# A change to a kernel

A Trainium2 kernel in raw Bass for eight cores. Each change is traced through the code before it is run; then its result is given, and at the end why.

## The inputs

From the reference program:

~~~python
kernel_name = 'mk_seq_postln_d1_jaxref_1024_abcb57'
def setup_inputs(seed: int = 0):
    np.random.seed(seed)
    _w = jnp.asarray
    def _L0_attn_setup():
        import jax, jax.numpy as jnp
        import numpy as np
        NUM_HEADS = 16
        HIDDEN = 1024
        ATTN_DIM = 64
        HEAD_OUT = 64
        OUT_DIM = 1024
        BATCH, SEQ = (2, 2048)
        def _split_heads(y, h):
            b, s, _ = y.shape
            return y.reshape(b, s, h, -1).transpose(0, 2, 1, 3)
        key = jax.random.key(seed)
        ks = jax.random.split(key, 9)
        s_in = 1.0 / np.sqrt(HIDDEN)
        s_o = 1.0 / np.sqrt(NUM_HEADS * HEAD_OUT)
        return {'x': jax.random.normal(ks[0], (BATCH, SEQ, HIDDEN), dtype=jnp.float32), 'Wq': jax.random.uniform(ks[1], (HIDDEN, NUM_HEADS * ATTN_DIM), jnp.float32, -s_in, s_in), 'bq': jax.random.uniform(ks[2], (NUM_HEADS * ATTN_DIM,), jnp.float32, -s_in, s_in), 'Wk': jax.random.uniform(ks[3], (HIDDEN, NUM_HEADS * ATTN_DIM), jnp.float32, -s_in, s_in), 'bk': jax.random.uniform(ks[4], (NUM_HEADS * ATTN_DIM,), jnp.float32, -s_in, s_in), 'Wv': jax.random.uniform(ks[5], (HIDDEN, NUM_HEADS * HEAD_OUT), jnp.float32, -s_in, s_in), 'bv': jax.random.uniform(ks[6], (HIDDEN, NUM_HEADS * HEAD_OUT)[1:], jnp.float32, -s_in, s_in), 'Wo': jax.random.uniform(ks[7], (NUM_HEADS * HEAD_OUT, OUT_DIM), jnp.float32, -s_o, s_o), 'bo': jax.random.uniform(ks[8], (OUT_DIM,), jnp.float32, -s_o, s_o)}
    _L0_attn_in = _L0_attn_setup()
    def _L0_ffn_setup():
        import jax, jax.numpy as jnp
        import numpy as np
        N_EMBD = 1024
        N_STATE = 4096
        key = jax.random.key(seed)
        k_x, k_w1, k_b1, k_w2, k_b2 = jax.random.split(key, 5)
        x = jax.random.normal(k_x, (4, 2048, N_EMBD), dtype=jnp.float32)
        w1 = jax.random.normal(k_w1, (N_EMBD, N_STATE), dtype=jnp.float32) * (1.0 / np.sqrt(N_EMBD))
        b1 = jax.random.normal(k_b1, (N_STATE,), dtype=jnp.float32) * 0.02
        w2 = jax.random.normal(k_w2, (N_STATE, N_EMBD), dtype=jnp.float32) * (1.0 / np.sqrt(N_STATE))
        b2 = jax.random.normal(k_b2, (N_EMBD,), dtype=jnp.float32) * 0.02
        return {'x': x, 'w1': w1, 'b1': b1, 'w2': w2, 'b2': b2}
    _L0_ffn_in = _L0_ffn_setup()
    _d = {
        "L0_attn_x": _L0_attn_in["x"],
        "L0_attn_Wq": _L0_attn_in["Wq"],
        "L0_attn_bq": _L0_attn_in["bq"],
        "L0_attn_Wk": _L0_attn_in["Wk"],
        "L0_attn_bk": _L0_attn_in["bk"],
        "L0_attn_Wv": _L0_attn_in["Wv"],
        "L0_attn_bv": _L0_attn_in["bv"],
        "L0_attn_Wo": _L0_attn_in["Wo"],
        "L0_attn_bo": _L0_attn_in["bo"],
        "L0_ffn_w1": _L0_ffn_in["w1"],
        "L0_ffn_b1": _L0_ffn_in["b1"],
        "L0_ffn_w2": _L0_ffn_in["w2"],
        "L0_ffn_b2": _L0_ffn_in["b2"],
    }
    _x0 = _d["L0_attn_x"]
    _d["L0_attn_x"] = jax.random.normal(jax.random.fold_in(jax.random.key(seed), 1), (8, 4096, 1024), dtype=_x0.dtype)
    del _x0
    return _d
~~~

## The kernel

This version passes the check below. Parts that the changes do not touch are left out, as marked.

~~~python
import numpy as np
from contextlib import ExitStack
import concourse.bass as bass
import concourse.mybir as mybir
from concourse.bass_utils import run_bass_kernel_spmd
F32 = mybir.dt.float32
BF16 = mybir.dt.bfloat16
AF = mybir.ActivationFunctionType
ALU = mybir.AluOpType
AXX = mybir.AxisListType.X
S = 4096
E = 1024
NP = 8
NQ = 8
NHC = 32
NDS = 16
ND = NQ * NP * NDS
NES = 8
NW = 10
NWB = 96
VW = 32 * 192
LAG = 2
EPS = 1e-5
SCALE = 0.125
U_T, U_F1, U_F2, U_END = 64, 80, 336, 592
QUOTA = [4] * 16 + [0, 0] + [4] * 52 + [64, 4, 4, 30] + [4] * 53 + [6]
L_GELU = (70, 73)
START = 4
KG = 7 * 8
NG = 52
G_T, G_F1, G_F2 = 8, 12, 44
CUM = [sum(QUOTA[:i + 1]) for i in range(len(QUOTA))]
def due(u):
    return next(i for i, c in enumerate(CUM) if c >= u)
def group_base(pq):
    return KG + NG * pq
def f2_order():
    seq = [(0, h) for h in range(LAG)]
    for h in range(LAG, NHC):
        seq += [(1, h - LAG), (0, h)]
    return seq + [(1, h) for h in range(NHC - LAG, NHC)]
F2_SEQ = f2_order()
F2_ENDS = (F2_SEQ.index((0, NHC - 1)) + 1, 64)
CHUNKS = [("x", 0), ("q", 0), ("q", 1), ("v", 0), ("v", 1), ("x", 1), ("x", 2), ("x", 3),
          ("k", 0), ("k", 1), ("x", 4), ("x", 5), ("x", 6), ("x", 7)]
ACT_CASTS = {-1: (0, 1, 2), 1: (3,), 4: (4,), 7: (5, 6), 11: (7, 8), 15: (9, 10), 19: (11,),
             23: (12,), 27: (13,)}
DVE_CASTS = {-1: (0, 1, 2, 3, 4), 3: (5, 6), 7: (7,), 11: (8,), 15: (9, 10), 19: (11,),
             23: (12,), 27: (13,)}
def build():
    nc = bass.Bass("TRN2", target_bir_lowering=False)
    def dram_in(name, shape):
        return nc.dram_tensor(name, shape, F32, kind="ExternalInput").ap()
# ... lines 54 to 68 left out
    y_d = nc.dram_tensor("y", [S, E], F32, kind="ExternalOutput").ap()
    def scratch(name, shape):
        return nc.dram_tensor(name, shape, BF16, kind="Internal").ap()
# ... lines 72 to 76 left out
    with ExitStack() as st0:
        def SB(*a):
            return st0.enter_context(nc.sbuf_tensor(*a))
        def PS(*a):
            return st0.enter_context(nc.psum_tensor(*a))
        def sem(name):
            return st0.enter_context(nc.semaphore(name))
        ld_c, ld_id = sem("ld_c"), sem("ld_id")
        ld_st = [sem("ld_st0"), sem("ld_st1")]
        act_cast, dve_cast = sem("act_cast"), sem("dve_cast")
        ld_wo = sem("ld_wo")
        q_out = [sem("q_out0"), sem("q_out1")]
        v_out = [sem("v_out0"), sem("v_out1")]
        k_out = [sem("k_out0"), sem("k_out1")]
        cast_w1, cast_w2 = sem("cast_w1"), sem("cast_w2")
        dve_const, dve_xsum, dve_mean = sem("dve_const"), sem("dve_xsum"), sem("dve_mean")
        pe_q, act_q = sem("pe_q"), sem("act_q")
        pe_v, dve_v = sem("pe_v"), sem("dve_v")
        pe_kap, dve_kap = sem("pe_kap"), sem("dve_kap")
        pe_k0, dve_k0 = sem("pe_k0"), sem("dve_k0")
        ld_k = [sem("ld_k0"), sem("ld_k1")]
        ld_v = [sem("ld_v0"), sem("ld_v1")]
        ld_q = [sem(f"ld_q{i}") for i in range(NP)]
        pe_s, act_exp = sem("pe_s"), sem("act_exp")
        pe_pv, pe_o = sem("pe_pv"), sem("pe_o")
        dve_raw, dve_dd = sem("dve_raw"), sem("dve_dd")
        dve_rc, dve_norm = sem("dve_rc"), sem("dve_norm")
        pe_fill, dve_fill = sem("pe_fill"), sem("dve_fill")
        ld_h = [sem("ld_h0"), sem("ld_h1")]
        gp_bo, gp_b2 = sem("gp_bo"), sem("gp_b2")
        dve_st, dve_agg, act_ln, act_rs = sem("dve_st"), sem("dve_agg"), sem("act_ln"), sem("act_rs")
        dve_h1b, gp_h1, dve_y = sem("dve_h1b"), sem("gp_h1"), sem("dve_y")
        ld_w = [sem(f"ld_w{i}") for i in range(NW)]
        pe_w2, act_gelu = sem("pe_w2"), sem("act_gelu")
        out_y = [sem("out_y0"), sem("out_y1")]
        eps_pp = SB("eps_pp", [128, 1], F32)
        idb = SB("idb", [128, 128], BF16)
        bq_pp = SB("bq_pp", [128, 8], F32)
        bk_pp = SB("bk_pp", [128, 8], F32)
        kap_pp = SB("kap_pp", [128, 8], F32)
        b1_pp = SB("b1_pp", [128, NHC], F32)
        xpart = SB("xpart", [128, NQ * 8], F32)
        xmean = SB("xmean", [128, 8], F32)
# ... lines 120 to 127 left out
        with ExitStack() as stA:
            def SBA(*a):
                return stA.enter_context(nc.sbuf_tensor(*a))
# ... lines 131 to 142 left out
        o_sb = [SB(f"o_sb{i}", [128, S], BF16) for i in range(2)]
        wo_sb = SB("wo_sb", [128, 8 * E], BF16)
        es_sb = [SB(f"es_sb{i}", [128, 1024], BF16) for i in range(NES)]
        v_sb = [SB(f"v_sb{i}", [128, VW], BF16) for i in range(2)]
        h_sb = [[SB(f"h_sb{i}_{t}", [128, E], F32) for t in range(4)] for i in range(2)]
        h1b_sb = [SB(f"h1b_sb{i}", [128, E], BF16) for i in range(2)]
        h1T_sb = SB("h1T_sb", [128, 8 * 512], BF16)
        hT_sb = SB("hT_sb", [128, NHC * 512], BF16)
        w_sb = w_lo + [SB(f"w_sb{i}", [128, 1024], BF16) for i in range(6, NW)]
        ps_s = [PS("ps_s0", [128, 1024], F32), PS("ps_s1", [128, 1024], F32)]
        ps_od = [PS("ps_od0", [128, 512], F32), PS("ps_od1", [128, 512], F32)]
        pf = [PS("pf0", [128, 512], F32), PS("pf1", [128, 512], F32)]
        qbank = [ps_s[i // 2][:, (i % 2) * 512:(i % 2 + 1) * 512] for i in range(4)]
        vbank = [ps_od[0], ps_od[1], pf[0], pf[1]]
        def block_starts(J):
            if J >= 128 + START and (J - START) % 128 == 0:
                return J // 128 - 1
            return None
        def chunk_dst(i, half):
            kind, n = CHUNKS[i]
            dst = {"x": xT, "q": wq_sb, "k": wk_sb, "v": wv_sb}[kind]
            return dst[:, n * 4096 + half * 2048: n * 4096 + half * 2048 + 2048]
        def wait_chunk(e, kind, n):
            i = CHUNKS.index((kind, n))
            e.wait_ge(act_cast, i + 1)
            e.wait_ge(dve_cast, i + 1)
        def pe_stage_a(e):
            for st in range(NQ):
                wait_chunk(e, "x", st)
                if st == 0:
                    wait_chunk(e, "q", 1)
                for fc in range(8):
                    n = st * 8 + fc
                    if n >= 4:
                        e.wait_ge(act_q, n - 3)
                    for cc in range(8):
                        m = e.matmul(qbank[n % 4],
                                     wq_sb[:, cc * E + fc * 128: cc * E + (fc + 1) * 128],
                                     xT[:, (st * 8 + cc) * 512:(st * 8 + cc + 1) * 512],
                                     start=(cc == 0), stop=(cc == 7))
                    m.then_inc(pe_q, 1)
                for j in range(4):
                    for half in range(2):
                        n = st * 8 + j * 2 + half
                        if n == 0:
                            wait_chunk(e, "v", 1)
                        if n >= 4:
                            e.wait_ge(dve_v, n - 3)
                        for cc in range(8):
                            x0 = (st * 8 + cc) * 512 + j * 128
                            m = e.matmul(vbank[n % 4][:], xT[:, x0:x0 + 128],
                                         wv_sb[:, cc * E + half * 512: cc * E + (half + 1) * 512],
                                         start=(cc == 0), stop=(cc == 7))
                        m.then_inc(pe_v, 1)
            wait_chunk(e, "k", 1)
            e.wait_ge(dve_mean, 2)
            e.wait_ge(act_q, 64)
            for fc in range(8):
                for cc in range(8):
                    m = e.matmul(ps_s[0][:, fc:fc + 1],
                                 wk_sb[:, cc * E + fc * 128: cc * E + (fc + 1) * 128],
                                 xmean_b[:, cc:cc + 1], start=(cc == 0), stop=(cc == 7))
            m.then_inc(pe_kap, 1)
            for st in range(NQ):
                if st < 4:
                    e.wait_ge(dve_v, 61 + st)
                else:
                    e.wait_ge(dve_k0, st - 3)
                for cc in range(8):
                    m = e.matmul(vbank[st % 4][:], wk_sb[:, cc * E: cc * E + 128],
                                 xT[:, (st * 8 + cc) * 512:(st * 8 + cc + 1) * 512],
                                 start=(cc == 0), stop=(cc == 7))
                m.then_inc(pe_k0, 1)
            e.wait_ge(dve_kap, 1)
            e.wait_ge(dve_k0, 8)
            e.wait_ge(dve_const, 3)
        def pe_kproj(e, J):
            n = J // 2
            p, st = n // 8 + 1, n % 8
            if J % 2 == 0 and n >= 2:
                e.wait_ge(dve_fill, n - 1)
            for cc in range(4 * (J % 2), 4 * (J % 2) + 4):
                m = e.matmul(pf[n % 2][:],
                             wk_sb[:, cc * E + p * 128: cc * E + (p + 1) * 128],
                             xT[:, (st * 8 + cc) * 512:(st * 8 + cc + 1) * 512],
                             start=(cc == 0), stop=(cc == 7))
            if J % 2:
                m.then_inc(pe_fill, 1)
        def pe_scores(e, g):
            pair, kc = g // 32, g % 32
            qc, p = pair // NP, pair % NP
            if kc == 0:
                if qc:
                    e.wait_ge(ld_k[p % 2], 16 * ((pair - NP) // 2 + 1))
                    e.wait_ge(ld_q[p], 16 * qc)
                elif p:
                    e.wait_ge(dve_fill, 8 * p)
            if g >= 2:
                e.wait_ge(act_exp, g - 1)
            for hh in range(2):
                m = e.matmul(ps_s[g % 2][:, hh * 512:(hh + 1) * 512],
                             k_sb[p % 2][hh * 64:(hh + 1) * 64, kc * 128:(kc + 1) * 128],
                             q_sb[hh * 64:(hh + 1) * 64, p * 512:(p + 1) * 512],
                             start=True, stop=True, tile_position=(hh * 64, 0))
            m.then_inc(pe_s, 1)
        def pe_values(e, j):
            pair, dj = j // NDS, j % NDS
            b = pair % 2
            if j == ND - 1:
                e.wait_ge(act_exp, 2 * ND)
            if dj == 0:
                e.wait_ge(ld_v[b], 16 * (pair // 2 + 1))
            for hh in range(2):
                if dj == 0 and pair:
                    e.wait_ge(dve_raw, 2 * (pair - 1) + hh + 1)
                for g in (2 * j, 2 * j + 1):
                    kc = g % 32
                    v0 = kc * 192 + hh * 64
                    m = e.matmul(ps_od[hh][:], v_sb[b][:, v0:v0 + 128],
                                 es_sb[g % NES][:, hh * 512:(hh + 1) * 512],
                                 start=(kc == 0), stop=(kc == 31))
                if hh == 0 and dj == NDS - 1:
                    m.then_inc(pe_o, 1)
            m.then_inc(pe_pv, 1)
        def pe_bank(e, n):
            e.wait_ge(dve_fill, n - 1)
        def pe_post(e, pq):
            base = group_base(pq)
            l = 0
            for tt in range(4):
                for half in range(2):
                    gi = tt * 2 + half
                    for cc in range(8):
                        while l < due(gi * 8 + cc + 1):
                            yield
                            l += 1
                        if cc == 0:
                            pe_bank(e, base + gi)
                        if gi == 0 and cc == 0:
                            e.wait_ge(ld_wo, 16)
                            e.wait_ge(dve_norm, 2 * NP * (pq + 1))
                        m = e.matmul(pf[gi % 2][:],
                                     o_sb[pq % 2][:, cc * 512 + tt * 128: cc * 512 + (tt + 1) * 128],
                                     wo_sb[:, cc * E + half * 512: cc * E + (half + 1) * 512],
                                     start=(cc == 0), stop=(cc == 7))
                    m.then_inc(pe_fill, 1)
            for tt in range(4):
                gi = G_T + tt
                while l < due(U_T + 4 * tt + 4):
                    yield
                    l += 1
                pe_bank(e, base + gi)
                e.wait_ge(dve_h1b, 4 * pq + tt + 1)
                if pq == 0 and tt == 0:
                    e.wait_ge(ld_id, 16)
                tb = pf[gi % 2][:].bitcast(BF16)
                for cc in range(8):
                    m = e.transpose(tb[:, cc * 128:(cc + 1) * 128],
                                    h1b_sb[tt % 2][:, cc * 128:(cc + 1) * 128], idb[:])
                m.then_inc(pe_fill, 1)
            for hc in range(NHC):
                gi = G_F1 + hc
                n = NWB * pq + hc
                for cc in range(8):
                    while l < due(U_F1 + hc * 8 + cc + 1):
                        yield
                        l += 1
                    if cc == 0:
                        pe_bank(e, base + gi)
                        e.wait_ge(ld_w[n % NW], 16 * (n // NW + 1))
                        if hc == 0:
                            e.wait_ge(dve_fill, base + G_F1)
                    m = e.matmul(pf[gi % 2][:], w_sb[n % NW][:, cc * 128:(cc + 1) * 128],
                                 h1T_sb[:, cc * 512:(cc + 1) * 512],
                                 start=(cc == 0), stop=(cc == 7))
                m.then_inc(pe_fill, 1)
            for q4 in range(4):
                tp = q4 // 2
                for i, (ab, hc) in enumerate(F2_SEQ):
                    while l < due(U_F2 + 64 * q4 + i + 1):
                        yield
                        l += 1
                    gi = G_F2 + 2 * q4 + ab
                    n = NWB * pq + NHC + q4 * 16 + hc // 2
                    if hc == 0:
                        pe_bank(e, base + gi)
                    if ab == 0 and hc % 2 == 0:
                        e.wait_ge(ld_w[n % NW], 16 * (n // NW + 1))
                    if q4 == 0 and ab == 0 and hc in (0, 24):
                        e.wait_ge(act_gelu, 2 * pq + 1 + hc // 24)
                    t0 = hc * 512 + (2 * tp + ab) * 128
                    m = e.matmul(pf[gi % 2][:], hT_sb[:, t0:t0 + 128],
                                 w_sb[n % NW][:, (hc % 2) * 512:(hc % 2 + 1) * 512],
                                 start=(hc == 0), stop=(hc == NHC - 1))
                    if hc == NHC - 1:
                        m.then_inc(pe_fill, 1)
                    elif ab == 1 and hc % 2 == 1:
                        m.then_inc(pe_w2, 1)
        def pe_program(e):
            pe_stage_a(e)
            posts = []
            for J in range(ND + 1):
                if J < ND:
                    pe_scores(e, 2 * J)
                    pe_scores(e, 2 * J + 1)
                if J:
                    pe_values(e, J - 1)
                if J < 2 * KG:
                    pe_kproj(e, J)
                pq = block_starts(J)
                if pq is not None:
                    posts.append(pe_post(e, pq))
                for post in posts:
                    next(post, None)
            for post in posts + [pe_post(e, NQ - 1)]:
                for _ in post:
                    pass
        def act_casts(e, n):
            for i in ACT_CASTS.get(n, ()):
                e.wait_ge(ld_st[i % 2], 16 * (i // 2 + 1))
                e.activation(chunk_dst(i, 0), xst[i % 2][:, 0:2048], AF.Copy).then_inc(act_cast, 1)
        def act_stage_a(e):
            act_casts(e, -1)
            e.wait_ge(ld_c, 16 * 6)
            for st in range(NQ):
                if st >= 3:
                    e.wait_ge(q_out[st % 2], 16 * ((st - 1) // 2))
                for fc in range(8):
# ... lines 371 to 375 left out
                    act_casts(e, n)
        def act_exps(e, g):
            if g == 0:
                e.wait_ge(v_out[0], 64)
                e.wait_ge(v_out[1], 64)
            if g >= NES:
                e.wait_ge(pe_pv, (g - NES) // 2 + 1)
            e.wait_ge(pe_s, g + 1)
            e.activation(es_sb[g % NES][:], ps_s[g % 2][:], AF.Exp,
                         scale=SCALE).then_inc(act_exp, 1)
        def act_rstd(e, pq, which, tp):
            n = 4 * pq + 2 * which + tp
            c = which * 4 + tp * 2
            e.wait_ge(dve_agg, 2 * (n + 1))
            e.activation(lnv_sb[:, c:c + 2], bass.AP(mv_sb, 2 * c + 1, [[16, 128], [2, 2]]),
                         AF.Ln, bias=eps_pp[:, 0:1]).then_inc(act_ln, 1)
            e.wait_ge(act_ln, n + 1)
            e.activation(rs_sb[:, c:c + 2], lnv_sb[:, c:c + 2], AF.Exp,
                         scale=-0.5).then_inc(act_rs, 1)
        def act_post(e, pq):
            base = group_base(pq)
            l = 0
            for tp in range(2):
                while l < due(32 * (tp + 1)) + 2:
                    yield
                    l += 1
                act_rstd(e, pq, 0, tp)
            while l < L_GELU[0]:
                yield
                l += 1
            e.wait_ge(dve_fill, base + G_F1 + 24)
            e.activation(hT_sb[:, 0:24 * 512], hT_sb[:, 0:24 * 512], AF.Gelu).then_inc(act_gelu, 1)
            while l < L_GELU[1]:
                yield
                l += 1
            e.wait_ge(dve_fill, base + G_F1 + 32)
            e.activation(hT_sb[:, 24 * 512:], hT_sb[:, 24 * 512:], AF.Gelu).then_inc(act_gelu, 1)
            for tp in range(2):
                while l < due(U_F2 + 128 * (tp + 1)) + 2:
                    yield
                    l += 1
                act_rstd(e, pq, 1, tp)
        def act_program(e):
            act_stage_a(e)
            posts = []
            for J in range(ND + 1):
                if J < ND:
                    act_exps(e, 2 * J)
                    act_exps(e, 2 * J + 1)
                pq = block_starts(J)
                if pq is not None:
                    posts.append(act_post(e, pq))
                for post in posts:
                    next(post, None)
            for post in posts + [act_post(e, NQ - 1)]:
                for _ in post:
                    pass
        def dve_casts(e, n):
            for i in DVE_CASTS.get(n, ()):
                e.wait_ge(ld_st[i % 2], 16 * (i // 2 + 1))
                e.tensor_copy(chunk_dst(i, 1), xst[i % 2][:, 2048:4096]).then_inc(dve_cast, 1)
        def dve_sums(e, st):
            wait_chunk(e, "x", st)
            e.reduce_sum(xpart[:, st * 8:(st + 1) * 8],
                         bass.AP(xT, st * 4096, [[NQ * 4096, 128], [512, 8], [1, 512]]),
                         axis=AXX).then_inc(dve_xsum, 1)
            if st == NQ - 1:
                e.wait_ge(dve_xsum, NQ)
                e.reduce_sum(xmean[:], bass.AP(xpart, 0, [[NQ * 8, 128], [1, 8], [8, NQ]]),
                             axis=AXX).then_inc(dve_mean, 1)
                e.wait_ge(dve_mean, 1)
                e.tensor_scalar(xmean_b[:], xmean[:], 1.0 / S, None,
                                ALU.mult).then_inc(dve_mean, 1)
        def dve_stage_a(e):
# ... lines 450 to 473 left out
            for st in range(NQ):
                e.wait_ge(pe_k0, st + 1)
                e.tensor_scalar(k_sb[0][:, st * 512:(st + 1) * 512], vbank[st % 4][:],
                                bk_pp[:, 0:1], kap_pp[:, 0:1],
                                ALU.add, ALU.subtract).then_inc(dve_k0, 1)
        def dve_kproj(e, n):
            p, st = n // 8 + 1, n % 8
            if p >= 2 and st == 0:
                e.wait_ge(k_out[p % 2], 16 * (p // 2))
            e.wait_ge(pe_fill, n + 1)
            e.tensor_scalar(k_sb[p % 2][:, st * 512:(st + 1) * 512], pf[n % 2][:],
                            bk_pp[:, p:p + 1], kap_pp[:, p:p + 1],
                            ALU.add, ALU.subtract).then_inc(dve_fill, 1)
        def dve_normalize(e, J):
            pair, dj = J // NDS - 1, J % NDS
            if pair < 0 or dj > 2:
                return
            qc, p = pair // NP, pair % NP
            if dj == 0:
                if pair:
                    e.wait_ge(dve_norm, 2 * pair)
                e.wait_ge(pe_o, pair + 1)
                e.tensor_copy(raw_sb[0][:], ps_od[0][:]).then_inc(dve_raw, 1)
                e.wait_ge(pe_pv, NDS * (pair + 1))
                e.tensor_copy(raw_sb[1][:], ps_od[1][:]).then_inc(dve_raw, 1)
                return
            if dj == 1:
                e.wait_ge(dve_raw, 2 * pair + 2)
                e.tensor_copy(dd_sb[0:64, :], raw_sb[0][64:128, :]).then_inc(dve_dd, 1)
                e.tensor_copy(dd_sb[64:128, :], raw_sb[1][0:64, :]).then_inc(dve_dd, 1)
            half = slice((dj - 1) * 256, dj * 256)
            e.wait_ge(dve_dd, 2 * pair + 2)
            e.reciprocal(dd_sb[:, half], dd_sb[:, half]).then_inc(dve_rc, 1)
            if dj == 2:
                if qc >= 2 and p == 0:
                    e.wait_ge(pe_fill, group_base(qc - 2) + G_T)
                e.wait_ge(dve_rc, 2 * (pair + 1))
                for hh in range(2):
                    rows = slice(64 * hh, 64 * hh + 64)
                    e.tensor_tensor(o_sb[qc % 2][rows, p * 512:(p + 1) * 512], raw_sb[hh][rows, :],
                                    dd_sb[rows, :], ALU.mult).then_inc(dve_norm, 1)
        def dve_stats(e, pq, which, tt, half):
            h = h_sb[pq % 2][tt]
            n = 16 * pq + 8 * which + 2 * tt + half
            c = which * 4 + tt
            e.bn_stats(st_sb[:, tt * 12 + half * 6: tt * 12 + half * 6 + 6],
                       h[:, half * 512:(half + 1) * 512]).then_inc(dve_st, 1)
            return n, c
        def dve_mean_var(e, pq, which, tt):
            c = which * 4 + tt
            e.bn_aggr(mv_sb[:, 2 * c:2 * c + 2], st_sb[:, tt * 12:(tt + 1) * 12]).then_inc(dve_agg, 1)
        def dve_apply(e, pq, which, tt):
            c = which * 4 + tt
            h = h_sb[pq % 2][tt]
            e.wait_ge(act_rs, 4 * pq + 2 * which + tt // 2 + 1)
            if which == 0 and tt >= 2:
                e.wait_ge(pe_fill, group_base(pq) + G_T + tt - 1)
            dst, signal = (h, dve_y) if which else (h1b_sb[tt % 2], dve_h1b)
            e.tensor_scalar(dst[:], h[:], mv_sb[:, 2 * c:2 * c + 1], rs_sb[:, c:c + 1],
                            ALU.subtract, ALU.mult).then_inc(signal, 1)
        def dve_transposed(e, pq, tt):
            gi = G_T + tt
            n = group_base(pq) + gi
            e.wait_ge(pe_fill, n + 1)
            e.tensor_copy(bass.AP(h1T_sb, tt * 128, [[4096, 128], [512, 8], [1, 128]]),
                          pf[gi % 2][:].bitcast(BF16).rearrange("p (c t) -> p c t", c=8),
                          ).then_inc(dve_fill, 1)
        def dve_post(e, pq):
# ... lines 542 to 545 left out
            for tt in range(4):
                for half in range(2):
                    gi = 2 * tt + half
                    cols = slice(half * 512, (half + 1) * 512)
                    while l < due(8 * gi + 8):
                        yield
                        l += 1
                    e.wait_ge(pe_fill, base + gi + 1)
                    e.wait_ge(gp_bo, 4 * pq + tt + 1)
                    e.tensor_tensor(h[tt][:, cols], pf[gi % 2][:], h[tt][:, cols],
                                    ALU.add).then_inc(dve_fill, 1)
                    e.wait_ge(dve_fill, base + gi + 1)
                    dve_stats(e, pq, 0, tt, half)
                nst += 2
# ... lines 560 to 573 left out
            for hc in range(NHC):
                gi = G_F1 + hc
                while l < due(U_F1 + 8 * hc + 8):
                    yield
                    l += 1
                e.wait_ge(pe_fill, base + gi + 1)
                e.tensor_scalar(hT_sb[:, hc * 512:(hc + 1) * 512], pf[gi % 2][:],
                                b1_pp[:, hc:hc + 1], None, ALU.add).then_inc(dve_fill, 1)
            for q4 in range(4):
                tp, half = q4 // 2, q4 % 2
                cols = slice(half * 512, (half + 1) * 512)
                for ab in range(2):
                    tt = 2 * tp + ab
                    gi = G_F2 + 2 * q4 + ab
                    while l < due(U_F2 + 64 * q4 + F2_ENDS[ab]):
                        yield
                        l += 1
                    e.wait_ge(pe_fill, base + gi + 1)
                    e.wait_ge(gp_b2, 4 * pq + tt + 1)
                    e.tensor_tensor(h[tt][:, cols], pf[gi % 2][:], h[tt][:, cols],
                                    ALU.add).then_inc(dve_fill, 1)
                    e.wait_ge(dve_fill, base + gi + 1)
                    dve_stats(e, pq, 1, tt, half)
                    nst += 1
                    if half:
                        e.wait_ge(dve_st, nst)
                        dve_mean_var(e, pq, 1, tt)
                if half:
                    for ab in range(2):
                        while l < due(U_F2 + 64 * q4 + 64) + 3 + ab:
                            yield
                            l += 1
                        dve_apply(e, pq, 1, 2 * tp + ab)
        def dve_program(e):
            dve_stage_a(e)
            posts = []
            for J in range(ND + 3):
                dve_normalize(e, J)
                if J < 2 * KG and J % 2:
                    dve_kproj(e, J // 2)
                pq = block_starts(J)
                if pq is not None:
                    posts.append(dve_post(e, pq))
                for post in posts:
                    next(post, None)
            for post in posts + [dve_post(e, NQ - 1)]:
                for _ in post:
                    pass
        def sp_stage_a(e):
            for i, (kind, n) in enumerate(CHUNKS):
# ... lines 624 to 626 left out
                if kind == "x":
                    src = xt_d[n * 128:(n + 1) * 128, :]
                else:
                    w = {"q": wq_d, "k": wk_d, "v": wv_d}[kind]
                    src = bass.AP(w.tensor, n * 512 * E, [[E, 128], [128 * E, 4], [1, E]])
# ... lines 632 to 634 left out
        def sp_constants(e):
            for src, dst in ((bq_d, bq_pp), (bk_d, bk_pp), (b1_d, b1_pp)):
                e.dma_start(dst[:], src).then_inc(ld_c, 16)
            for src, dst in ((bv_d, bv_bc), (bo_d, bo_bc), (b2_d, b2_bc)):
                e.dma_start(dst[:], bass.AP(src.tensor, 0, [[0, 128], [1, E]])).then_inc(ld_c, 16)
        def sp_load_v(e, pair):
            b = pair % 2
            if pair == 0:
                e.wait_ge(v_out[0], 64)
                e.wait_ge(v_out[1], 64)
                e.wait_ge(q_out[0], 16 * 3)
                e.wait_ge(q_out[1], 16 * 4)
            p = pair % NP
            e.dma_start(v_sb[b][:], v_d[p * 128:(p + 1) * 128, :]).then_inc(ld_v[b], 16)
        def sp_attention(e, J):
            pair = J // NDS
            qc, p = pair // NP, pair % NP
            if J % NDS == 0:
                if pair:
                    e.wait_ge(pe_pv, NDS * pair)
                if qc == 0:
                    if p:
                        e.wait_ge(dve_fill, 8 * p)
                    else:
                        e.wait_ge(dve_k0, 8)
                    e.dma_start(k_d[p * 128:(p + 1) * 128, :], k_sb[p % 2][:]).then_inc(k_out[p % 2], 16)
                if pair + 1 < NQ * NP:
                    sp_load_v(e, pair + 1)
                    p1 = (pair + 1) % NP
                    if pair + 1 >= NP:
                        e.wait_ge(k_out[p1 % 2], 16 * (p1 // 2 + 1))
                        e.dma_start(k_sb[p1 % 2][:], k_d[p1 * 128:(p1 + 1) * 128, :]).then_inc(ld_k[p1 % 2], 16)
                if 1 <= pair and (pair - 1) // NP + 1 < NQ:
                    qn, p0 = (pair - 1) // NP + 1, (pair - 1) % NP
                    e.dma_start(q_sb[:, p0 * 512:(p0 + 1) * 512],
                                q_d[qn * 128:(qn + 1) * 128, p0 * 512:(p0 + 1) * 512],
                                ).then_inc(ld_q[p0], 16)
            if J % 128 == 113:
                if qc == 0:
                    e.wait_ge(pe_fill, KG)
                if qc >= 2:
                    e.wait_ge(out_y[qc % 2], 64 * (qc // 2))
                for tt in range(4):
                    t0 = qc * 512 + tt * 128
                    e.dma_start(h_sb[qc % 2][tt][:], x_d[t0:t0 + 128, :]).then_inc(ld_h[qc % 2], 16)
        def sp_post(e, pq):
            l = 0
            for tt in range(4):
                while l < due(U_F2 + 128 * (tt // 2 + 1)) + 4 + tt % 2:
                    yield
                    l += 1
                e.wait_ge(dve_y, 4 * pq + tt + 1)
                t0 = pq * 512 + tt * 128
                e.dma_start(y_d[t0:t0 + 128, :], h_sb[pq % 2][tt][:]).then_inc(out_y[pq % 2], 16)
        def sp_program(e):
            sp_stage_a(e)
            sp_load_v(e, 0)
            posts = []
            for J in range(ND + 1):
                if J < ND:
                    sp_attention(e, J)
                pq = block_starts(J)
                if pq is not None:
                    posts.append(sp_post(e, pq))
                for post in posts:
                    next(post, None)
            for post in posts + [sp_post(e, NQ - 1)]:
                for _ in post:
                    pass
            e.wait_ge(out_y[0], 64 * 4)
            e.wait_ge(out_y[1], 64 * 4)
        def gp_stage_a(e):
            e.dma_start(idb[:], id_d).then_inc(ld_id, 16)
            for st in range(NQ):
                if st:
                    e.wait_ge(act_q, 8 * (st + 1))
# ... lines 711 to 718 left out
            e.dma_start(bass.AP(wo_sb, 0, [[8 * E, 128], [E, 8], [1, E]]),
                        bass.AP(wo_d.tensor, 0, [[E, 128], [128 * E, 8], [1, E]]),
                        ).then_inc(ld_wo, 16)
        def gp_cast(e, i):
            src, dst, signal = (w1_d, w1s_d, cast_w1) if i < 16 else (w2_d, w2s_d, cast_w2)
            r0 = (i % 16) * 256
            e.dma_start(dst[r0:r0 + 256, :], src[r0:r0 + 256, :]).then_inc(signal, 16)
        def gp_load_w(e, n):
            if n >= NW:
                pq, c = (n - NW) // NWB, (n - NW) % NWB
                q4, i = (c - NHC) // 16, (c - NHC) % 16
                if c < NHC:
                    e.wait_ge(pe_fill, group_base(pq) + G_F1 + c + 1)
                elif i == 15:
                    e.wait_ge(pe_fill, group_base(pq) + G_F2 + 2 * q4 + 2)
                else:
                    e.wait_ge(pe_w2, 15 * (4 * pq + q4) + i + 1)
            c = n % NWB
            if c < NHC:
                src = w1s_d[c * 128:(c + 1) * 128, :]
            else:
                row = (((c - NHC) // 16) % 2) * 16 + (c - NHC) % 16
                src = w2s_d[row * 128:(row + 1) * 128, :]
            e.dma_start(w_sb[n % NW][:], src).then_inc(ld_w[n % NW], 16)
        def load_due(c):
            if c < NW:
                return 0
            c -= NW
            if c < NHC:
                return due(U_F1 + 8 * c + 8)
            q4, i = (c - NHC) // 16, (c - NHC) % 16
            return due(U_F2 + 64 * q4 + F2_SEQ.index((1, 2 * i + 1)) + 1)
        def gp_add_bo(e, pq, tt):
            e.wait_ge(ld_h[pq % 2], 64 * (pq // 2 + 1))
            h = h_sb[pq % 2][tt]
            e.tensor_tensor(h[:], h[:], bo_bc[:], ALU.add).then_inc(gp_bo, 1)
        def gp_residual(e, pq, tt):
            h = h_sb[pq % 2][tt]
            n = 4 * pq + tt + 1
            e.wait_ge(dve_h1b, n)
            e.tensor_scalar(h[:], h[:], mv_sb[:, 2 * tt:2 * tt + 1], rs_sb[:, tt:tt + 1],
                            ALU.subtract, ALU.mult).then_inc(gp_h1, 1)
            e.wait_ge(gp_h1, n)
            e.tensor_tensor(h[:], h[:], b2_bc[:], ALU.add).then_inc(gp_b2, 1)
        def gp_post(e, pq):
            loads = 0
            for l in range(len(QUOTA)):
                while loads < NWB and load_due(loads) <= l:
                    gp_load_w(e, NWB * pq + loads)
                    loads += 1
                for tt in range(4):
                    if l == due(U_F1) + 1 + 2 * tt:
                        gp_residual(e, pq, tt)
                yield
        def gp_program(e):
            gp_stage_a(e)
            e.wait_ge(ld_c, 16 * 6)
            posts = []
            for J in range(ND + 1):
                if J < 96 and J % 3 == 0:
                    gp_cast(e, J // 3)
                    e.wait_ge(pe_pv, J + 1)
                if J == 120:
                    e.wait_ge(cast_w1, 16 * 16)
                    e.wait_ge(cast_w2, 16 * 16)
                if J < ND and 121 <= J % 128 <= 124:
                    gp_add_bo(e, J // 128, J % 128 - 121)
                pq = block_starts(J)
                if pq is not None:
                    posts.append(gp_post(e, pq))
                for post in posts:
                    next(post, None)
            for post in posts + [gp_post(e, NQ - 1)]:
                for _ in post:
                    pass
        with nc.Block() as block:
            @block.tensor
            def _(eng):
                pe_program(eng)
            @block.scalar
            def _(eng):
                act_program(eng)
            @block.vector
            def _(eng):
                dve_program(eng)
            @block.sync
            def _(eng):
                sp_program(eng)
            @block.gpsimd
            def _(eng):
                gp_program(eng)
    return nc
_ID = np.eye(128, dtype=np.float32)
# ... lines 812 to 816 left out
    row = lambda a: f(a).reshape(1, -1)
# ... lines 818 to 833 left out
~~~

## The check

Each version is built for the chip and then run in the instruction-level simulator with its race detector on. The run must end, and the outputs must be finite and agree with the reference within bounds. A version can fail by a data race, a semaphore race, a deadlock, NaN or inf, wrong values, a read of memory that it has not written, or a refusal by the build. The simulator fills memory that was never written with NaN and refuses most reads of bytes that still belong to an earlier tile. The race detector takes semaphore waits and drains, with what follows from them, as order. Queue order serves between TensorE's matmuls and transposes, except in the row-tile case below; on another engine it does not order a compute instruction's write after an earlier compute instruction's read, whatever the distance. It also counts as data races, when nothing orders them, two engines on one PSUM bank and 32-partition quadrant, reads included; two matmuls from different row tiles of one tiling mode into one bank and quadrant; and two Pool instructions in which different Q7 cores both read or both write the same 16 partitions, the cores being counted from each operand's start partition. A wait on an engine's compute instruction covers its earlier compute instructions. Most reads of SBUF or PSUM bytes last written under another tensor's name are refused, padding included.

## Change 1, to the kernel above

~~~diff
--- before.py
+++ after.py
@@ -19,19 +19,32 @@
 NW = 10
 NWB = 96
 VW = 32 * 192
-LAG = 2
+LAG = 4
 EPS = 1e-5
 SCALE = 0.125
 U_T, U_F1, U_F2, U_END = 64, 80, 336, 592
-QUOTA = [4] * 16 + [0, 0] + [4] * 52 + [64, 4, 4, 30] + [4] * 53 + [6]
+QUOTA = [4] * 16 + [0, 0] + [4] * 52 + [64, 4, 4, 32] + [4] * 54
 L_GELU = (70, 73)
 START = 4
 KG = 7 * 8
 NG = 52
 G_T, G_F1, G_F2 = 8, 12, 44
 CUM = [sum(QUOTA[:i + 1]) for i in range(len(QUOTA))]
+ROWS = {"lo": slice(0, 64), "hi": slice(64, 128), "all": slice(0, 128)}
 def due(u):
     return next(i for i, c in enumerate(CUM) if c >= u)
+def slot(u):
+    l = due(u)
+    return 4 * l + min(u - 1 - (CUM[l - 1] if l else 0), 3)
+def split(J):
+    if J >= ND or J % NDS == 0:
+        return False
+    if J < 2 * KG:
+        return True
+    if J < 128 + START:
+        return False
+    l = (J - START) % 128
+    return QUOTA[l] == 4 and not U_T < CUM[l] <= U_F1
 def group_base(pq):
     return KG + NG * pq
 def f2_order():
@@ -216,17 +229,30 @@
             e.wait_ge(dve_kap, 1)
             e.wait_ge(dve_k0, 8)
             e.wait_ge(dve_const, 3)
-        def pe_kproj(e, J):
+        def pe_part(J, part):
+            if split(J):
+                return part
+            return "all" if part == "lo" else None
+        def pe_mm(e, out, lhsT, rhs, part, start, stop):
+            r = ROWS[part]
+            if part == "all":
+                return e.matmul(out, lhsT, rhs, start=start, stop=stop)
+            return e.matmul(out, lhsT[r, :], rhs[r, :], start=start and part == "hi",
+                            stop=stop and part == "lo", tile_position=(r.start, 0))
+        def pe_kproj(e, J, part, i):
+            part = pe_part(J, part)
+            if part is None:
+                return
             n = J // 2
             p, st = n // 8 + 1, n % 8
-            if J % 2 == 0 and n >= 2:
+            cc = 4 * (J % 2) + i
+            if cc == 0 and n >= 2 and part != "lo":
                 e.wait_ge(dve_fill, n - 1)
-            for cc in range(4 * (J % 2), 4 * (J % 2) + 4):
-                m = e.matmul(pf[n % 2][:],
-                             wk_sb[:, cc * E + p * 128: cc * E + (p + 1) * 128],
-                             xT[:, (st * 8 + cc) * 512:(st * 8 + cc + 1) * 512],
-                             start=(cc == 0), stop=(cc == 7))
-            if J % 2:
+            m = pe_mm(e, pf[n % 2][:],
+                      wk_sb[:, cc * E + p * 128: cc * E + (p + 1) * 128],
+                      xT[:, (st * 8 + cc) * 512:(st * 8 + cc + 1) * 512],
+                      part, cc == 0, cc == 7)
+            if cc == 7 and part != "hi":
                 m.then_inc(pe_fill, 1)
         def pe_scores(e, g):
             pair, kc = g // 32, g % 32
@@ -245,52 +271,66 @@
                              q_sb[hh * 64:(hh + 1) * 64, p * 512:(p + 1) * 512],
                              start=True, stop=True, tile_position=(hh * 64, 0))
             m.then_inc(pe_s, 1)
-        def pe_values(e, j):
+        def pe_values(e, j, part, i):
             pair, dj = j // NDS, j % NDS
             b = pair % 2
-            if j == ND - 1:
-                e.wait_ge(act_exp, 2 * ND)
-            if dj == 0:
-                e.wait_ge(ld_v[b], 16 * (pair // 2 + 1))
-            for hh in range(2):
-                if dj == 0 and pair:
+            hh, g = i // 2, 2 * j + i % 2
+            kc = g % 32
+            if part != "hi":
+                if j == ND - 1 and i == 0:
+                    e.wait_ge(act_exp, 2 * ND)
+                if dj == 0 and i == 0:
+                    e.wait_ge(ld_v[b], 16 * (pair // 2 + 1))
+                if dj == 0 and pair and i % 2 == 0:
                     e.wait_ge(dve_raw, 2 * (pair - 1) + hh + 1)
-                for g in (2 * j, 2 * j + 1):
-                    kc = g % 32
-                    v0 = kc * 192 + hh * 64
-                    m = e.matmul(ps_od[hh][:], v_sb[b][:, v0:v0 + 128],
-                                 es_sb[g % NES][:, hh * 512:(hh + 1) * 512],
-                                 start=(kc == 0), stop=(kc == 31))
-                if hh == 0 and dj == NDS - 1:
+            v0 = kc * 192 + hh * 64
+            r = ROWS[part]
+            vals = v_sb[b][r, v0:v0 + 128]
+            probs = es_sb[g % NES][r, hh * 512:(hh + 1) * 512]
+            if part == "all":
+                m = e.matmul(ps_od[hh][:], vals, probs, start=(kc == 0), stop=(kc == 31))
+            else:
+                m = e.matmul(ps_od[hh][:], vals, probs, start=(kc == 0 and part == "lo"),
+                             stop=(kc == 31 and part == "hi"), tile_position=(r.start, 0))
+            if part != "lo":
+                if i == 1 and dj == NDS - 1:
                     m.then_inc(pe_o, 1)
-            m.then_inc(pe_pv, 1)
+                if i == 3:
+                    m.then_inc(pe_pv, 1)
         def pe_bank(e, n):
             e.wait_ge(dve_fill, n - 1)
-        def pe_post(e, pq):
+        def pe_post(e, pq, which):
             base = group_base(pq)
-            l = 0
+            k = 0
             for tt in range(4):
                 for half in range(2):
                     gi = tt * 2 + half
                     for cc in range(8):
-                        while l < due(gi * 8 + cc + 1):
+                        u = gi * 8 + cc + 1
+                        while k < slot(u):
                             yield
-                            l += 1
-                        if cc == 0:
+                            k += 1
+                        part = pe_part(128 * (pq + 1) + START + due(u), which)
+                        if part is None:
+                            continue
+                        if part != "lo" and cc == 0:
                             pe_bank(e, base + gi)
-                        if gi == 0 and cc == 0:
-                            e.wait_ge(ld_wo, 16)
-                            e.wait_ge(dve_norm, 2 * NP * (pq + 1))
-                        m = e.matmul(pf[gi % 2][:],
-                                     o_sb[pq % 2][:, cc * 512 + tt * 128: cc * 512 + (tt + 1) * 128],
-                                     wo_sb[:, cc * E + half * 512: cc * E + (half + 1) * 512],
-                                     start=(cc == 0), stop=(cc == 7))
-                    m.then_inc(pe_fill, 1)
+                            if gi == 0:
+                                e.wait_ge(ld_wo, 16)
+                                e.wait_ge(dve_norm, 2 * NP * (pq + 1))
+                        m = pe_mm(e, pf[gi % 2][:],
+                                  o_sb[pq % 2][:, cc * 512 + tt * 128: cc * 512 + (tt + 1) * 128],
+                                  wo_sb[:, cc * E + half * 512: cc * E + (half + 1) * 512],
+                                  part, cc == 0, cc == 7)
+                        if part != "hi" and cc == 7:
+                            m.then_inc(pe_fill, 1)
             for tt in range(4):
                 gi = G_T + tt
-                while l < due(U_T + 4 * tt + 4):
+                while k < slot(U_T + 4 * tt + 4):
                     yield
-                    l += 1
+                    k += 1
+                if which == "hi":
+                    continue
                 pe_bank(e, base + gi)
                 e.wait_ge(dve_h1b, 4 * pq + tt + 1)
                 if pq == 0 and tt == 0:
@@ -304,57 +344,79 @@
                 gi = G_F1 + hc
                 n = NWB * pq + hc
                 for cc in range(8):
-                    while l < due(U_F1 + hc * 8 + cc + 1):
+                    u = U_F1 + hc * 8 + cc + 1
+                    while k < slot(u):
                         yield
-                        l += 1
-                    if cc == 0:
+                        k += 1
+                    part = pe_part(128 * (pq + 1) + START + due(u), which)
+                    if part is None:
+                        continue
+                    if part != "lo" and cc == 0:
                         pe_bank(e, base + gi)
                         e.wait_ge(ld_w[n % NW], 16 * (n // NW + 1))
                         if hc == 0:
                             e.wait_ge(dve_fill, base + G_F1)
-                    m = e.matmul(pf[gi % 2][:], w_sb[n % NW][:, cc * 128:(cc + 1) * 128],
-                                 h1T_sb[:, cc * 512:(cc + 1) * 512],
-                                 start=(cc == 0), stop=(cc == 7))
-                m.then_inc(pe_fill, 1)
+                    m = pe_mm(e, pf[gi % 2][:], w_sb[n % NW][:, cc * 128:(cc + 1) * 128],
+                              h1T_sb[:, cc * 512:(cc + 1) * 512], part, cc == 0, cc == 7)
+                    if part != "hi" and cc == 7:
+                        m.then_inc(pe_fill, 1)
             for q4 in range(4):
                 tp = q4 // 2
                 for i, (ab, hc) in enumerate(F2_SEQ):
-                    while l < due(U_F2 + 64 * q4 + i + 1):
+                    u = U_F2 + 64 * q4 + i + 1
+                    while k < slot(u):
                         yield
-                        l += 1
+                        k += 1
+                    part = pe_part(128 * (pq + 1) + START + due(u), which)
+                    if part is None:
+                        continue
                     gi = G_F2 + 2 * q4 + ab
                     n = NWB * pq + NHC + q4 * 16 + hc // 2
-                    if hc == 0:
-                        pe_bank(e, base + gi)
-                    if ab == 0 and hc % 2 == 0:
-                        e.wait_ge(ld_w[n % NW], 16 * (n // NW + 1))
-                    if q4 == 0 and ab == 0 and hc in (0, 24):
-                        e.wait_ge(act_gelu, 2 * pq + 1 + hc // 24)
+                    if part != "lo":
+                        if hc == 0:
+                            pe_bank(e, base + gi)
+                        if ab == 0 and hc % 2 == 0:
+                            e.wait_ge(ld_w[n % NW], 16 * (n // NW + 1))
+                        if q4 == 0 and ab == 0 and hc in (0, 24):
+                            e.wait_ge(act_gelu, 2 * pq + 1 + hc // 24)
                     t0 = hc * 512 + (2 * tp + ab) * 128
-                    m = e.matmul(pf[gi % 2][:], hT_sb[:, t0:t0 + 128],
-                                 w_sb[n % NW][:, (hc % 2) * 512:(hc % 2 + 1) * 512],
-                                 start=(hc == 0), stop=(hc == NHC - 1))
-                    if hc == NHC - 1:
-                        m.then_inc(pe_fill, 1)
-                    elif ab == 1 and hc % 2 == 1:
-                        m.then_inc(pe_w2, 1)
+                    m = pe_mm(e, pf[gi % 2][:], hT_sb[:, t0:t0 + 128],
+                              w_sb[n % NW][:, (hc % 2) * 512:(hc % 2 + 1) * 512],
+                              part, hc == 0, hc == NHC - 1)
+                    if part != "hi":
+                        if hc == NHC - 1:
+                            m.then_inc(pe_fill, 1)
+                        elif ab == 1 and hc % 2 == 1:
+                            m.then_inc(pe_w2, 1)
         def pe_program(e):
             pe_stage_a(e)
-            posts = []
+            first, second = [], []
             for J in range(ND + 1):
                 if J < ND:
                     pe_scores(e, 2 * J)
+                pq = block_starts(J - 1)
+                if pq is not None:
+                    second.append(pe_post(e, pq, "lo"))
+                for i in range(4):
+                    if 1 <= J <= 2 * KG:
+                        pe_kproj(e, J - 1, "lo", i)
+                    for post in second:
+                        next(post, None)
+                    if J >= 2 and split(J - 1):
+                        pe_values(e, J - 2, "hi", i)
+                if J < ND:
                     pe_scores(e, 2 * J + 1)
-                if J:
-                    pe_values(e, J - 1)
-                if J < 2 * KG:
-                    pe_kproj(e, J)
                 pq = block_starts(J)
                 if pq is not None:
-                    posts.append(pe_post(e, pq))
-                for post in posts:
-                    next(post, None)
-            for post in posts + [pe_post(e, NQ - 1)]:
+                    first.append(pe_post(e, pq, "hi"))
+                for i in range(4):
+                    if J:
+                        pe_values(e, J - 1, "lo" if split(J) else "all", i)
+                    if J < 2 * KG:
+                        pe_kproj(e, J, "hi", i)
+                    for post in first:
+                        next(post, None)
+            for post in second + [pe_post(e, NQ - 1, "lo")]:
                 for _ in post:
                     pass
         def act_casts(e, n):
@@ -421,12 +483,13 @@
             for J in range(ND + 1):
                 if J < ND:
                     act_exps(e, 2 * J)
-                    act_exps(e, 2 * J + 1)
-                pq = block_starts(J)
+                pq = block_starts(J - 1)
                 if pq is not None:
                     posts.append(act_post(e, pq))
                 for post in posts:
                     next(post, None)
+                if J < ND:
+                    act_exps(e, 2 * J + 1)
             for post in posts + [act_post(e, NQ - 1)]:
                 for _ in post:
                     pass
@@ -609,9 +672,9 @@
             posts = []
             for J in range(ND + 3):
                 dve_normalize(e, J)
-                if J < 2 * KG and J % 2:
-                    dve_kproj(e, J // 2)
-                pq = block_starts(J)
+                if 2 <= J <= 2 * KG and J % 2 == 0:
+                    dve_kproj(e, J // 2 - 1)
+                pq = block_starts(J - 1)
                 if pq is not None:
                     posts.append(dve_post(e, pq))
                 for post in posts:
@@ -693,7 +756,7 @@
             for J in range(ND + 1):
                 if J < ND:
                     sp_attention(e, J)
-                pq = block_starts(J)
+                pq = block_starts(J - 1)
                 if pq is not None:
                     posts.append(sp_post(e, pq))
                 for post in posts:
@@ -783,7 +846,7 @@
                     e.wait_ge(cast_w2, 16 * 16)
                 if J < ND and 121 <= J % 128 <= 124:
                     gp_add_bo(e, J // 128, J % 128 - 121)
-                pq = block_starts(J)
+                pq = block_starts(J - 1)
                 if pq is not None:
                     posts.append(gp_post(e, pq))
                 for post in posts:
~~~

### Trace

**Step 1. The hunks.**
1. `LAG` goes from 2 to 4. `QUOTA` is reshaped. `ROWS`, `slot` and `split` are new.
2. `pe_part` and `pe_mm` are new. `pe_kproj` handles one chunk and one row half per call, writing `pf`.
3. `pe_values` handles one of four matmuls, as "lo", "hi" or "all", writing `ps_od`.
4. `pe_post` becomes a "hi" and a "lo" generator stepped four times per J. It touches `pf`, `pe_fill`, `pe_w2` and the waits.
5. `pe_program` interleaves the lo and hi pieces.
6. `act_program`, `dve_program`, `sp_program` and `gp_program` start their posts at `block_starts(J - 1)`. DVE's kproj moves one J later.

**Step 2. Constants.** `QUOTA` has 16+2+52+4+54 = 128 entries. The sum is 64+0+208 = 272, then 336, 340, 344, 376, then 54·4 = 216, giving 592 = `U_END`. For l=18 to 21, CUM is 68, 72, 76 and 80. Those transpose entries are not split, because of `not U_T < CUM[l] <= U_F1`. The totals agree.

**Step 3. Do both generators stay in step with J?** "hi" is appended at J=132 for pq=0 and gets four `next` calls in that J, so layer l runs at J=132+l. That equals `128 * (pq + 1) + START + due(u)`. "lo" is appended at J=133, so its layer l runs one J later. For pq=6, l≥124 gives J≥1024, where `split` is False, so "lo" does those whole. pq=7 is whole throughout. No unit is lost or doubled.

**Step 4. Do the halves of values match?** Iteration J calls `pe_values(e, J - 1, "lo" if split(J) else "all", i)`. Iteration J+1 calls `pe_values(..., "hi", i)` on the same j under `split(J)`. At J=1 this is lo of j=0 with start, and its hi runs at J=2. At J=16 it is "all" because J%16==0, so the last j of a pair finishes in time for `pe_o`. At J=1024 the last j is "all", and hi of j=1022 runs first. Each product is added once, with start on its first half and stop on its second.

**Step 5. Can the moved waits deadlock?**
- For F2 with LAG=4, (0,31) sits at index 59, and (1,28) to (1,31) fill 60 to 63. Bank 0's lo end therefore runs in the first section of the next J. The next group's hi start comes in a later layer, so `pe_bank` waits on a lo already issued.
- For gelu with pq=0, layer 71's hi runs at J=203 and needs `act_gelu` 1. ACT's l=70 is also J=203, after `act_exps(e, 2 * J)`, whose scores precede. It needs `dve_fill` through hc=23, from DVE l=69 at J=202.
- (0,24) is index 45, u=382, layer 75, J=207. The second gelu is at J=206.
- `act_exps` at g=2J waits `pe_pv` J-3, that is j=J-4, whose hi runs at J-2.

No cycle appears.

**Step 6. Operands.** The halves are 64 rows by 128 columns at `tile_position` (0,0) or (64,0), the same form as the scores. `lhsT[r, :]` and `rhs[r, :]` start at the same partition. These are legal row tiles. Their output spans all 128 partitions of one bank, so both row tiles write every quadrant of that bank.

**Step 7. What orders lo against hi in `ps_od`?** Take J=4, where `split` is True from J=1 to 15.
- Iteration 3, second section: scores(7), then lo of j=2, with i=0,1 writing `ps_od[0]` from row tile 0 and i=2,3 writing `ps_od[1]`. kproj hi is interleaved, writing `pf`.
- Iteration 4, first section: scores(8), then kproj lo i=0 and hi of j=2 i=0. The latter writes `ps_od[0]` from row tile 64.

The lo matmuls of j=2 increment nothing, because `pe_pv` and `pe_o` sit under `if part != "lo"`. The only wait between them on PE is in scores(8): `e.wait_ge(act_exp, g - 1)`, that is `act_exp` ≥ 7, which is exp(6). exp(6) waits `pe_s` ≥ 7, raised by scores(6) at the head of iteration 3. That covers PE work up to scores(6), which precedes the lo matmuls of j=2. The wait does not reach them.

**Step 8. Could another edge carry it?** `pe_values` "hi" performs no wait, and kproj "lo" performs none either (`part != "lo"`). The wait on `ld_v` or `dve_raw` belongs to lo at dj=0 and concerns earlier data. Only queue order remains. The Trainium skill's TensorE page reports matmuls starting and finishing in program order, but its PSUM page says different row tiles may not use one bank at the same time and leaves that synchronization to software. The check states that queue order does not serve across row tiles of one tiling mode into one bank and quadrant.

**Step 9. The opposite direction.** Hi of j=2 i=1 writes `ps_od[0]` in iteration 4. After scores(9), which waits `act_exp` ≥ 8, that is exp(7) and `pe_s` 8 from scores(7), lo of j=3 i=0 writes `ps_od[0]` from row tile 0. scores(7) was issued in iteration 3, before that hi matmul. This pair is unordered too.

**Step 10. kproj.** At J=0, hi of cc 0 to 3 writes `pf[0]` from row tile 64. In iteration 1, kproj lo i=0 writes `pf[0]` from row tile 0. Between them is scores(2), waiting `act_exp` ≥ 1, from scores(0), issued before those hi matmuls. The earliest unordered pair is therefore in J=0 and J=1. `pe_mm` repeats the shape in projection, F1 and F2.

**Step 11. Do the interposed scores help by distance?** They sit between hi i=3 and lo i=0 into one bank, a deliberate spacing, and interleaved neighbours do use different banks. Spacing is not a semaphore wait or a drain. The scores' own matmuls are on the same two row tiles and write `ps_s`, so they add no wait on the pending half.

**Step 12. Other engines.** DVE's kproj at even J reads `pf[n%2]` after `pe_fill`, raised by the lo half last in queue. A wait on it covers the earlier hi half. `pe_w2` likewise rides on lo. Parts of `dve_post` and `gp_stage_a` are left out and are not judged.

**Step 13. Weighing.** Counts, generators, waits and arithmetic hold, so a hang or wrong sums look unlikely. The fault met first is kproj hi at J=0 against kproj lo at J=1 in `pf[0]`, followed by the `ps_od` pairs. These are different row tiles of one mode in one bank and all quadrants, with no semaphore path on any schedule. The forecast is a data race. The remaining doubt is whether the detector accepts the spacing by scores as order.

Verdict before the run: it fails with a data race (chance of passing: 23 in 100).

### Result

The version failed with a data race.

~~~text
PsumBankConflict: PSUM bank conflict (core 0): PE WRITE(pf0) and the earlier PE WRITE(pf0) both use PSUM bank 6, partitions 0-31, and nothing orders them: the earlier instruction is PE instruction #1172 and engine PE is only synchronized with PE instructions through #1158. PSUM collision: two Tensor Engine matmuls from different row tiles (stationary operands at SBUF partitions 64 and 0, tiling mode 64x128) write the same PSUM bank quadrant (partitions 0-127 and 0-127) without ordering. The PE array runs different row tiles of one tiling mode concurrently; on trn2 this is NRT error 1004 (PSUM_COLLISION) at 4 or more fp32 columns per matmul and silently wrong sums at 1-2 columns.
Prior Instruction I-1375 :  PE Matmult out=[dt.float32@pf0_set:[[512, 128], [1, 512]]] in=[dt.bfloat16@xT_set+2100736:[[32768, 64], [1, 512]], dt.bfloat16@wk_sb_set+531584:[[8192, 64], [1, 128]]] start_tensor_calc=False stop_tensor_calc=False tile_size=(64, 128) tile_position=(64, 0) 
Current Instruction I-1379 :  PE Matmult out=[dt.float32@pf0_set:[[512, 128], [1, 512]]] in=[dt.bfloat16@xT_set+2048:[[32768, 64], [1, 512]], dt.bfloat16@wk_sb_set+4224:[[8192, 64], [1, 128]]] start_tensor_calc=False stop_tensor_calc=False tile_size=(64, 128) tile_position=(0, 0) 
~~~

## Trying a fix

Step 10 found this fault: earlier I-1375 is the `pe_kproj` hi at position 64, current I-1379 the lo at 0, both in `pf0`, bank 6; the known order ends at #1158, the pending write is #1172. Each section needs a wait covering its predecessor.

~~~diff
--- before.py
+++ after.py
@@ -38,5 +38,5 @@
     return 4 * l + min(u - 1 - (CUM[l - 1] if l else 0), 3)
 def split(J):
-    if J >= ND or J % NDS == 0:
+    if J >= ND - 1 or J % NDS == 0:
         return False
     if J < 2 * KG:
@@ -241,5 +241,8 @@
                             stop=stop and part == "lo", tile_position=(r.start, 0))
         def pe_kproj(e, J, part, i):
-            part = pe_part(J, part)
+            if J % NDS == NDS - 1:
+                part = "all" if part == "hi" else None
+            else:
+                part = pe_part(J, part)
             if part is None:
                 return
@@ -272,4 +275,5 @@
                              start=True, stop=True, tile_position=(hh * 64, 0))
             m.then_inc(pe_s, 1)
+            e.wait_ge(pe_s, g + 1)
         def pe_values(e, j, part, i):
             pair, dj = j // NDS, j % NDS
@@ -673,6 +677,6 @@
             for J in range(ND + 3):
                 dve_normalize(e, J)
-                if 2 <= J <= 2 * KG and J % 2 == 0:
-                    dve_kproj(e, J // 2 - 1)
+                if J < 2 * KG and J % 2:
+                    dve_kproj(e, J // 2)
                 pq = block_starts(J - 1)
                 if pq is not None:
~~~

The `pe_s` wait covers each preceding section; J=1024 lacks scores, so J=1023 becomes whole. A hidden deadlock is closed too: scores(32) waits `dve_fill` 8, but the lo half of J=15 came after it, and DVE's `dve_normalize` at J=16 preceded `dve_kproj` 7. Now J=15 runs whole in its second section and DVE takes it at J=15. The own-engine wait cannot block itself. Left-out DVE lines and whole-to-half transitions remain the risk. Chance of passing: 80 in 100.

The patched version passed the check.

The run confirms that the patched version passes; it was not run on a chip. The race is cured, but with more order than needed: PE awaits each scores group itself, also at J=113 to 131, where no halves run, so the scores no longer overlap the next section. Whole `pe_kproj` chunks at every J%16==15 and the whole J=1023 give up part of the split. No run tested a hunk alone. Step 10 names J=0 and J=1, the message's pair is J=1 and J=2.

## Why change 1 failed

The rule that decides the case comes from the check: queue order does not serve across row tiles of one mode into one PSUM bank and quadrant, so here each half needs a wait or a drain that covers the halves from the other row tile issued before it into its bank. Before the change these sums used undivided matmuls, where queue order served.

The PSUM page gives error 1004 for such writes when they run together. The TensorE page has matmuls finish in program order, and scores lie between. Harm on a chip is unclear.

The trace in hindsight. The forecast was right. Steps 7 and 8 decided it: only the scores' older `act_exp` wait separates the two row tiles.

Step 10 is false in its first pair: "At J=0, hi of cc 0 to 3 writes `pf[0]` from row tile 64". `split(0)` is False because 0 % 16 is 0, so `pe_part` returns None for "hi", and J=1 issues those chunks as "all". Its "earliest unordered pair is therefore in J=0 and J=1" and step 13's "kproj hi at J=0 against kproj lo at J=1" fall with it; the reported pair is J=1 against J=2.

Step 5's "No cycle appears" is false too, and with it step 13's claim that the waits hold and a hang looks unlikely. At J=16, scores(32) waits `dve_fill` ≥ 8. The eighth count needs the `pe_fill` of cc=7 of `pe_kproj(e, 15, "lo", 3)`, which PE issues only after scores(32) in that same iteration, so PE waits on its own later matmul. The race at J=2 was reported first, and no run showed the deadlock; the patched version removes it by reading the code.

The result settles step 13's doubt about spacing. The `ps_od` pairs of steps 7 and 9 were not reported; the patched version orders them with `pe_s` ≥ 9 and `pe_s` ≥ 10 at J=4.

To carry over. When a full-height matmul is split into row tiles that write one PSUM bank and quadrant, look for a semaphore wait or a drain between the two halves, whichever comes first, and evaluate the split predicate at the first iterations before naming the pair.
